# A change to a kernel

A Trainium2 kernel in raw Bass. Each change is traced through the code before it is run; then its result is given, and at the end why.

## The inputs

The reference program's inputs, by name, type and shape:

~~~text
L0_attn_a_x: float32 [4, 2048, 256]
L0_attn_a_W: float32 [256, 256]
L0_attn_a_b: float32 [256]
L0_attn_b_Wq: float32 [1024, 256]
L0_attn_b_bq: float32 [1024]
L0_attn_b_Wk: float32 [1024, 256]
L0_attn_b_bk: float32 [1024]
L0_attn_b_Wv: float32 [1024, 256]
L0_attn_b_bv: float32 [1024]
L0_attn_b_Wo: float32 [256, 1024]
L0_attn_b_bo: float32 [256]
L0_ffn_W_r: float32 [256, 256]
L0_ffn_W_k: float32 [256, 256]
L0_ffn_W_v: float32 [256, 256]
L0_ffn_mu_r: float32 [256]
L0_ffn_mu_k: float32 [256]
~~~

## The kernel

This version passes the check below. Parts that the changes do not touch are left out, as marked.

~~~python
from collections import namedtuple
from contextlib import ExitStack
import concourse.bass as bass
import numpy as np
from concourse import mybir
F32 = mybir.dt.float32
F32R = mybir.dt.float32r
F16 = mybir.dt.float16
BF16 = mybir.dt.bfloat16
U32 = mybir.dt.uint32
U8 = mybir.dt.uint8
ALU = mybir.AluOpType
ACT = mybir.ActivationFunctionType
AX = mybir.AxisListType
P = 128
BATCH, SEQ, C = 4, 2048, 256
NBLK = BATCH * SEQ // P
BPB = SEQ // P
CK = C // P
EPS = 1e-5
HEADS, HD = 16, 64
QKV = HEADS * HD
GROUP = 4
# ... lines 24 to 40 left out
    pool.wait_ge(made, n)
    nc.gpsimd.affine_select(out=tile[:, :], in_=tile[:, :], compare_op=ALU.not_equal, fill=1.0,
                            base=0, pattern=[[-1, P]], channel_multiplier=1).then_inc(made, 1)
FfnStage = namedtuple("FfnStage", "sync gpsimd vector scalar tensor power eps zero ready moved stores CHUNKS SLOTS "
                      "VALUED valued mix_made low_made r_done relu_made act_made gated_made x_made")
AttentionStage = namedtuple("AttentionStage", "sync gpsimd vector scalar tensor STEPS XT_ALL PT_ALL v_done v_low stored "
                            "xt_in q_roped s_done p_low pt_in top_made ctx_made x_made RB")
PREPARED = {"raw": 0, "w_h": 32768, "w_l": 45056, "wo_h": 57344, "wo_l": 61440}
F = 65536
D = F + 118912
PREPARED["w_all"] = D
FIRST = {"x": F, "xn": F + 24576, "behind": F + 32768, "mix": F + 49184, "mix_h": F + 57376, "mix_l0": F + 73760,
         "mix_l1": F + 81952, "relu": F + 90144, "va": F + 90144, "act": F + 94240, "gate": F + 102432,
         "gated": F + 110624, "wa": D, "ba": D + 2048, "w_raw": D + 3072, "vb": D + 7168}
# ... lines 55 to 66 stand in the diff
    def sb(what, shape, dt=F32):
        return stack.enter_context(nc.sbuf_tensor(f"ffn_{what}", shape, dt))
    return (sb("w_h", [P, 2, CK, C], F32R), sb("w_l", [P, 2, CK, C], F32R), sb("w_v", [P, CK, C]),
            sb("mu", [P, 2, CK]), sb("mu_rest", [P, 2, CK]), sb("ident", [P, P]))
def ffn_stage(nc, stack, name, x_in, x_out, tiles, place, banks, first=None, weights=None, value=None, side=None,
              past=None):
    CB = 4
    N = CB * P
    CHUNKS = NBLK // CB
    CPB = CHUNKS // BATCH
    SLOTS = 6
    AHEAD = 4
    R, K = 0, 1
    HIGH, LOW = 0, 1
# ... lines 81 to 94 left out
    def sem(what):
        return stack.enter_context(nc.semaphore(f"{name}_{what}"))
    def sb(what, shape, dt=F32):
        if what in place:
            return nc.alloc_sbuf_tensor_at(f"{name}_{what}", shape, dt, offset=place[what])
        return stack.enter_context(nc.sbuf_tensor(f"{name}_{what}", shape, dt))
# ... lines 101 to 112 left out
    x = sb("x", [P, SLOTS, CB, C])
    xn = sb("xn", [P, 2, CB, C])
    stats = sb("stats", [P, 2, CB, 6])
    mv = sb("mv", [P, 2, CB, 2])
    veps = sb("veps", [P, 2, CB])
    rstd = sb("rstd", [P, 2, CB])
    shift = sb("shift", [P, 2, CB])
# ... lines 120 to 129 left out
    gate = sb("gate", [P, 2, 2, 2 * C])
    gated = sb("gated", [P, 2, 2, 2 * C])
# ... lines 132 to 140 left out
    stats_made = sem("stats_made")
    mv_made = sem("mv_made")
# ... lines 143 to 145 left out
    xn_made = sem("xn_made")
# ... lines 147 to 161 left out
    if weights is not None:
        wr_t, wk_t, wv_t, mu_r, mu_k = weights
        w_raw = sb("w_raw", [P, 2, CK, C])
# ... lines 165 to 167 left out
    if value is not None:
        value_wt, value_b = value
        wa = sb("wa", [P, CK, C])
        ba = sb("ba", [P, C])
        vb = sb("vb", [P, BATCH, C])
        va = sb("va", [BATCH, C])
# ... lines 174 to 195 left out
    def sync(sp):
        need = Need(sp)
        if value is not None:
            sp.dma_start(va[:, :], x_in[1, 0:NBLK:BPB, :]).then_inc(value_in, 16)
        def fetch(c):
            if real(c):
# ... lines 202 to 206 left out
                sp.dma_start(x[:, c % SLOTS, :, :], chunk(x_in, c)).then_inc(moved[c % SLOTS], 16)
# ... lines 208 to 211 left out
        def step(c):
            if value is not None:
                fetch(c + AHEAD)
                store(c - 1)
            else:
                store(c - 1)
                fetch(c + AHEAD)
            if weights is not None and c == -AHEAD:
                for w, ap in ((WR, wr_t), (WK, wk_t)):
                    sp.dma_start(w_raw[:, w, :, :], ap.rearrange("(k p) c -> p k c", p=P)).then_inc(w_in, 16)
                sp.dma_start(w_v[:, :, :], wv_t.rearrange("(k p) c -> p k c", p=P)).then_inc(wv_in, 16)
            if side is not None:
                if c == 0:
                    sp.wait_ge(w_in, 32)
                side.sync(sp, c)
# ... lines 227 to 230 left out
    def gpsimd(pool):
        need = Need(pool)
# ... lines 233 to 244 left out
        def std_of(c):
            if real(c):
                pool.wait_ge(mv_made, c + 1)
                need(xn_made, 2 * (c - 1))
                nc.gpsimd.tensor_tensor(veps[:, c % 2, :], mv[:, c % 2, :, 1], eps[:, :],
                                        ALU.add).then_inc(veps_made, 1)
                pool.wait_ge(veps_made, c + 1)
                nc.gpsimd.tensor_tensor(rstd[:, c % 2, :], veps[:, c % 2, :], power[:, :],
# ... lines 253 to 258 left out
        def take(c, h):
            if real(c):
                pool.wait_ge(moved[c % SLOTS], loads(c))
                pool.wait_ge(vb_made, c // CPB + 1)
                row = vb[:, c // CPB, :].unsqueeze(1).broadcast_to([P, 2, C])
                nc.gpsimd.tensor_tensor(x[:, c % SLOTS, 2 * h:2 * h + 2, :], x[:, c % SLOTS, 2 * h:2 * h + 2, :], row,
                                        ALU.add).then_inc(valued, 1)
        def step(c):
            if value is not None:
                take(c + 3, 0)
                std_of(c + 2)
                take(c + 3, 1)
                add_gated(c - 1, 0)
                add_gated(c - 1, 1)
            else:
                add_gated(c - 2, 1)
                std_of(c + 2)
                add_gated(c - 1, 0)
        return step
    def vector(dve):
        need = Need(dve)
        if value is not None:
            dve.wait_ge(value_in, 16)
            nc.vector.bn_stats(va_moments[:, :], va[:, :]).then_inc(va_stats, 1)
            dve.wait_ge(va_stats, 1)
            nc.vector.bn_aggr(va_mean[:, :], va_moments[:, :]).then_inc(va_mv, 1)
            dve.wait_ge(va_rstd, 1)
            nc.vector.tensor_scalar(va[:, :], va[:, :], va_mean[:, 0:1], va_stds[:, 1:2], ALU.subtract,
                                    ALU.mult).then_inc(va_xn, 1)
        def value_of(b):
            dve.wait_ge(va_done, b + 1)
            nc.vector.tensor_tensor(vb[:, b, :], (v_ps, r_ps)[b // 2][:, b % 2, 0:C], ba[:, :],
# ... lines 291 to 296 left out
        def weights_low():
            dve.wait_ge(w_high, 1)
            nc.vector.tensor_tensor(w_l[:, :, :, :], w_raw[:, :, :, :], w_h[:, :, :, :].bitcast(F32),
                                    ALU.subtract).then_inc(w_low, 1)
        def moments(c):
            if real(c):
                if value is not None:
                    dve.wait_ge(valued, done(c, 1, 2))
                else:
                    dve.wait_ge(moved[c % SLOTS], loads(c))
                need(shift_made, c - 1)
                for j in range(CB):
                    last = nc.vector.bn_stats(stats[:, c % 2, j, :], x[:, c % SLOTS, j, :])
                last.then_inc(stats_made, 1)
                dve.wait_ge(stats_made, c + 1)
                need(rstd_made, c - 1)
                for j in range(CB):
                    last = nc.vector.bn_aggr(mv[:, c % 2, j, :], stats[:, c % 2, j, :])
                last.then_inc(mv_made, 1)
        def shift_of(c):
            if real(c):
                dve.wait_ge(rstd_made, c + 1)
                need(xn_made, 2 * (c - 1))
                nc.vector.scalar_tensor_tensor(shift[:, c % 2, :], mv[:, c % 2, :, 0], -1.0, rstd[:, c % 2, :],
                                               ALU.mult, ALU.mult).then_inc(shift_made, 1)
# ... lines 322 to 333 left out
        def low_of(c, m):
            if real(c):
# ... lines 336 to 341 left out
                nc.vector.tensor_tensor(mix_l[c % 2][:, m, :, :], mix[:, m, :, :],
                                        mix_h[:, c % 2, m, :, :].bitcast(F32),
                                        ALU.subtract).then_inc(low_made, 1)
# ... lines 345 to 351 left out
        def step(c):
            low_of(c, K)
            if value is not None:
                shift_of(c + 2)
                low_of(c, R)
                gate_value(c - 1, 0)
                gate_value(c - 1, 1)
                moments(c + 3)
                mixed(c + 1, R, 0)
                mixed(c + 1, K, 1)
                mixed(c + 1, K, 0)
                mixed(c + 1, R, 1)
                if c == -2:
                    weights_low()
                    for b in range(1, BATCH):
                        value_of(b)
            else:
                gate_value(c - 2, 1)
                moments(c + 2)
                low_of(c, R)
                mixed(c + 1, K, 1)
                gate_value(c - 1, 0)
                shift_of(c + 2)
                mixed(c + 1, K, 0)
                mixed(c + 1, R, 0)
                mixed(c + 1, R, 1)
            if side is not None:
                side.vector(dve, c)
        def opening(residual):
# ... lines 381 to 384 left out
            moments(1)
            shift_of(1)
            moments(2)
# ... lines 388 to 391 left out
            shift_of(2)
        return step, moments, shift_of, opening
    def scalar(act_e):
        need = Need(act_e)
        def edge(c):
            if real(c) and c % 2 == 0:
# ... lines 398 to 400 left out
                if c % CPB == 0:
                    act_e.wait_ge(first.ready if first is not None else ready, 3)
                    nc.scalar.activation(behind[:, :, :, 0:1], zero[:, :, :, :], ACT.Copy).then_inc(edge_made, 1)
                else:
                    act_e.wait_ge(behind_made, done(c - 1, 3, 4))
                    nc.scalar.activation(behind[:, :, :, 0:1], behind[:, :, :, 2 * N:2 * N + 1],
                                         ACT.Copy).then_inc(edge_made, 1)
# ... lines 408 to 413 left out
        if value is not None:
            edge(0)
            act_e.wait_ge(va_t, 1)
            nc.scalar.activation(mix[:, 0, :, :].rearrange("p k (b t) -> p k b t", b=BATCH),
                                 t_ps[:, :, 0:BATCH].unsqueeze(3).broadcast_to([P, CK, BATCH, P]),
                                 ACT.Copy).then_inc(va_xt, 1)
        if weights is not None:
            act_e.wait_ge(w_in, 32)
            nc.scalar.activation(w_h[:, :, :, :], w_raw[:, :, :, :], ACT.Copy).then_inc(w_high, 1)
        if weights is not None:
            act_e.wait_ge(rest_made, 1)
        def behind_of(c, m, k):
            if real(c):
# ... lines 427 to 433 left out
                nc.scalar.activation(behind[:, m, k, at:at + N], t_ps[:, k, :], ACT.Copy,
                                     scale=mu_rest[:, m, k:k + 1]).then_inc(behind_made, 1)
        def high_of(c, m):
            if real(c):
# ... lines 438 to 442 left out
                nc.scalar.activation(mix_h[:, c % 2, m, :, :], mix[:, m, :, :], ACT.Copy).then_inc(high_made, 1)
        def normalize(c, part):
            if real(c):
                act_e.wait_ge(shift_made, c + 1)
                need(t_done, turned(c - 2, 0))
                if past is not None and c == 0:
                    act_e.wait_ge(past.v_done[1], past.STEPS)
                if value is not None and c == 0:
                    act_e.wait_ge(va_t, 1)
                for j in (2 * part, 2 * part + 1):
                    last = nc.scalar.activation(xn[:, c % 2, j, :], x[:, c % SLOTS, j, :], ACT.Identity,
                                                bias=shift[:, c % 2, j:j + 1], scale=rstd[:, c % 2, j:j + 1])
                last.then_inc(xn_made, 1)
# ... lines 456 to 473 left out
        def step(c):
            if value is not None:
                square_of(c, 1)
                square_of(c, 0)
                normalize(c + 2, 0)
                normalize(c + 2, 1)
                high_of(c + 1, K)
                high_of(c + 1, R)
                sigmoid_of(c, 0)
                if c != -2:
                    edge(c + 2)
                behind_of(c + 2, K, 1)
                sigmoid_of(c, 1)
                behind_of(c + 2, R, 1)
                behind_of(c + 2, K, 0)
                if side is not None:
                    side.scalar(act_e, c)
                relu_of(c + 1, 1)
                behind_of(c + 2, R, 0)
                relu_of(c + 1, 0)
            else:
                normalize(c + 2, 0)
                high_of(c + 1, K)
                sigmoid_of(c, 1)
                normalize(c + 2, 1)
                high_of(c + 1, R)
                relu_of(c + 1, 0)
                edge(c + 2)
                behind_of(c + 2, R, 1)
                sigmoid_of(c, 0)
                behind_of(c + 2, K, 1)
                relu_of(c + 1, 1)
                behind_of(c + 2, R, 0)
                behind_of(c + 2, K, 0)
                square_of(c + 1, 0)
                square_of(c + 1, 1)
        def early(context_high):
            normalize(0, 0)
            normalize(0, 1)
# ... lines 513 to 518 left out
        def opening():
            high_of(0, K)
            high_of(0, R)
            normalize(1, 0)
            normalize(1, 1)
# ... lines 524 to 532 left out
    def tensor(pe):
        need = Need(pe)
# ... lines 535 to 537 left out
        if value is not None:
# ... lines 539 to 544 left out
            for b in range(BATCH):
                for k in range(CK):
                    last = nc.tensor.matmul((v_ps, r_ps)[b // 2][:, b % 2, 0:C],
# ... lines 548 to 550 left out
        def transposes(c, k):
            if real(c):
                if past is not None and c == 0:
                    pe.wait_ge(past.v_low[0], past.STEPS)
                pe.wait_ge(xn_made, 2 * (c + 1))
# ... lines 556 to 576 left out
        def receptance(c, h):
            if real(c):
                pe.wait_ge(low_made, done(c, MATRIX_NTH[R], 2))
                need(gate_made, gated_by(c - 1, h))
                for j in range(2):
                    t = (2 * h + j) * P
                    for n, (wp, xp) in enumerate(TERMS):
                        for k in range(CK):
                            last = nc.tensor.matmul(
                                r_ps[:, h, j * C:(j + 1) * C],
# ... lines 587 to 589 left out
        def values(c, h):
            if real(c):
# ... lines 592 to 598 left out
                for j in range(2):
                    t = (2 * h + j) * P
                    for k in range(CK):
                        last = nc.tensor.matmul(v_ps[:, h, j * C:(j + 1) * C], act[:, c % 2, k, t:t + P],
                                                w_v[:, k, :], start=k == 0, stop=k == CK - 1)
                last.then_inc(v_done, 1)
        def step(c):
            values(c - 1, 0)
            if value is not None:
                transposes(c + 1, 1)
                transposes(c + 1, 0)
                values(c - 1, 1)
                keys_of(c, 1)
                keys_of(c, 0)
                receptance(c, 0)
                receptance(c, 1)
            else:
                keys_of(c, 0)
                transposes(c + 1, 1)
                keys_of(c, 1)
                transposes(c + 1, 0)
                receptance(c, 1)
                receptance(c, 0)
                values(c - 1, 1)
# ... lines 623 to 638 left out
class Prepared:
    QN, KN, VN, ON = range(4)
    def __init__(self, nc, stack, place, wq_t, wk_t, wv_t, wo_t, bq, bk):
        def sb(what, shape, dt=F32):
            if what in place:
                return nc.alloc_sbuf_tensor_at(f"pre_{what}", shape, dt, offset=place[what])
            return stack.enter_context(nc.sbuf_tensor(f"pre_{what}", shape, dt))
        def sem(what):
            return stack.enter_context(nc.semaphore(f"pre_{what}"))
# ... lines 648 to 653 left out
        self.wo_h = sb("wo_h", [P, QKV // P, C], F16)
        self.wo_l = sb("wo_l", [P, QKV // P, C], F16)
        self.bias = sb("bias", [P, 2, QKV // P])
# ... lines 657 to 676 left out
    def sync(self, sp, c):
        if c == 0:
# ... lines 679 to 681 left out
            for n, ap in enumerate(self.bias_sources):
                sp.dma_start(self.bias[:, n, :], ap).then_inc(self.raw_in, 16)
# ... lines 684 to 696 left out
    def vector(self, dve, c):
# ... lines 698 to 703 left out
        if c == self.MAX_AT[-1]:
            nc.vector.tensor_reduce(self.b_max[:, :], self.bias[:, :, :], AX.X, ALU.max,
# ... lines 706 to 709 left out
        if c == self.SCALE_AT:
# ... lines 711 to 725 left out
            nc.vector.tensor_scalar(self.bias[:, 0, :], self.bias[:, 0, :], w_up[:, 0:1], None, ALU.mult)
            nc.vector.tensor_scalar(self.bias[:, 1, :], self.bias[:, 1, :], w_up[:, 1:2], None, ALU.mult)
            nc.vector.scalar_tensor_tensor(self.s_scale[:, :], w_pow[:, 0:1], -SCALE, w_pow[:, 1:2], ALU.mult, ALU.mult)
            nc.vector.tensor_tensor(self.o_down[:, :], w_pow[:, 2:3], w_pow[:, 3:4], ALU.mult)
        if c - 1 in self.CAST_AT:
# ... lines 731 to 733 left out
            nc.vector.scalar_tensor_tensor(low, raw, w_up_of(self, n), high, ALU.mult,
                                           ALU.subtract).then_inc(self.w_low, 1)
    def scalar(self, act, c):
        if c in self.CAST_AT:
# ... lines 738 to 740 left out
            self.nc.scalar.activation(high, raw, ACT.Copy, scale=w_up_of(self, n)).then_inc(self.w_high, 1)
def w_up_of(prepared, n):
    return prepared.w_up[:, n:n + 1]
def attention_stage(nc, stack, x_in, x_out, place, banks, pre, past, bv, bo, cos, sin):
    SB = 4
    NS = NBLK // SB
    SPB = SEQ // (SB * P)
# ... lines 748 to 753 left out
    SLOTS = NG + 2 * SB
    HB = 4
    RB = 4
    def sem(what):
        return stack.enter_context(nc.semaphore(f"at_{what}"))
    def sb(what, shape, dt=F32):
        if what in place:
            return nc.alloc_sbuf_tensor_at(f"at_{what}", shape, dt, offset=place[what])
        return stack.enter_context(nc.sbuf_tensor(f"at_{what}", shape, dt))
    w = (pre.w_h, pre.w_l)
    wo = (pre.wo_h, pre.wo_l)
    bias = pre.bias
    ct = pre.raw[:, :, :].rearrange("p a b -> p (a b)").bitcast(F16).rearrange(
        "p (r g e b a t) -> p r g e b a t", r=2, g=NG, e=2, b=SB, a=2)
    bv_cols = sb("bv_cols", [P, WCOLS])
    out_bias = sb("out_bias", [P, C])
# ... lines 770 to 776 stand in the diff
    rstd = sb("rstd", [P, SB])
    shift = sb("shift", [P, SB])
    power = sb("power", [P, SB])
    eps = sb("eps", [P, SB])
    x_halves = sb("x_halves", [P, 2, SB, C], F16)
    xt = sb("xt", [P, 2, 2, SB, CK, P], F16)
    x_res = sb("x_res", [P, RB, C])
    k_first = sb("k_first", [P, SB * P])
    q_first = sb("q_first", [P, SB * P])
    k_by = sb("k_by", [P, 4, SB * P])
    q_by = sb("q_by", [P, 4, SB * P])
    qt = sb("qt", [P, 2, 2, SB * P])
    kt = sb("kt", [P, 2, SLOTS, P])
    v_h = sb("v_h", [P, SLOTS, GROUP, VE], F16)
    v_l = sb("v_l", [P, SLOTS, GROUP, HD], F16)
    prob = sb("prob", [P, 2, GROUP, 2 * P])
    top = sb("top", [P, 2, GROUP])
    halves = sb("halves", [P, HB, 2, GROUP, 2 * P], F16)
    pt = sb("pt", [P, 2, 2, GROUP, 2, P], F16)
    inv = sb("inv", [P, GROUP, 1])
    ctx = sb("ctx", [P, 2, SB, GROUP * HD])
    c_halves = sb("c_halves", [P, 2, SB, GROUP * HD], F16)
    bv_wide = sb("bv_wide", [P, WCOLS, P])
    s_ps, pr_ps, c_ps, o_ps = banks
    made = sem("made")
    const_in = sem("const_in")
    bv_made = sem("bv_made")
# ... lines 804 to 810 stand in the diff
    stats_made = sem("stats_made")
    mv_made = sem("mv_made")
    veps_made = sem("veps_made")
    rstd_made = sem("rstd_made")
    shift_made = sem("shift_made")
    xn_made = sem("xn_made")
    x_high = sem("x_high")
    x_low = sem("x_low")
    xt_in = [sem("xt_in0"), sem("xt_in1")]
    k_done = [sem("k_first_done"), sem("k_second_done")]
    q_done = [sem("q_first_done"), sem("q_second_done")]
    v_done = [sem("v_first_done"), sem("v_second_done")]
    k_copied = sem("k_copied")
    q_copied = sem("q_copied")
# ... lines 825 to 847 left out
    def step(t):
        return 0 <= t < STEPS
    def big(S):
        return 0 <= S < NS
# ... lines 852 to 866 left out
    def turned_of(n, alone):
        rows_of = pt[:, n % 2, :, :, :, :].rearrange("p e h s t -> p (e h s) t")
# ... lines 869 to 872 left out
        return sum(1 for before in range(t + 1) if before // NG % SPB != SPB - 1)
    def valued(t, b):
        return 3 * (t % 2) + b if b < SB - 1 else 6 + t % 6
# ... lines 876 to 878 left out
    def own(t, b):
        return NG + SB * (t % 2) + b
    def sync(sp):
        need = Need(sp)
        def turn_p(t, b):
            if step(t):
                n = 4 * t + b
                sp.wait_ge(p_low, n + 1)
                need(pv_done, n - 1)
                if n < 2:
                    sp.wait_ge(past.x_made, 2 * past.CHUNKS)
                sp.dma_start(turned_of(n, alone(t, b)), halves_of(n, alone(t, b)).rearrange("p e h k -> p (e h k)"),
                             transpose=True).then_inc(pt_in[n % 2], 16)
        def turn_context(t):
            if step(t):
                sp.wait_ge(ct_low, t + 1)
                need(o_done, SB * (t // NG - 1))
                sp.dma_start(ct[:, t // NG % 2, t % NG, :, :, :, :].rearrange("p e b a t -> p (e b a) t"),
                             c_halves[:, :, :, :].rearrange("p e b c -> p (e b c)"),
# ... lines 898 to 917 stand in the diff
                    need(q_made[n], NG * (S - 1))
                    need(k_made[n], NG * (S - 1))
                at = SB * P * (S % SPB)
                for e, table in enumerate((cos, sin)):
                    sp.dma_start(tables[:, S % 2, e, :], table[:, at:at + SB * P]).then_inc(tab_in[S % 2], 16)
        def load_residual(i):
            if step(i):
                need(stored[i % RB], 16 * (i // RB))
                if i < RB:
                    sp.wait_ge(past.low_made, 2 * past.CHUNKS)
                sp.dma_start(x_res[:, i % RB, :], x_in[:, i, :]).then_inc(res_in[i % RB], 16)
        def store(i):
            if step(i):
                sp.wait_ge(x_made, i + 1)
# ... lines 932 to 944 stand in the diff
            store(t - 6)
            if g == 0 and S >= 0:
# ... lines 947 to 956 stand in the diff
        def key_product(t, n):
            if step(t):
                r = t // NG % 2
                pool.wait_ge(tab_in[r], tab_ready(t // NG))
                pool.wait_ge(k_copied, t + 1)
                need(k_roped[n // 2], t)
                nc.gpsimd.tensor_tensor(k_by[:, n, :], k_first[:, :], tables[:, r, n // 3, :],
                                        ALU.mult).then_inc(k_made[n], 1)
        def query_product(t, n):
            if step(t):
                r = t // NG % 2
                pool.wait_ge(tab_in[r], tab_ready(t // NG))
                pool.wait_ge(q_copied, t + 1)
                need(q_roped[n // 2], t)
                nc.gpsimd.tensor_tensor(q_by[:, n, :], q_first[:, :], tables[:, r, n // 3, :],
                                        ALU.mult).then_inc(q_made[n], 1)
        def key(t, half):
            if step(t):
                pool.wait_ge(k_made[2 * half], t + 1)
                pool.wait_ge(k_made[2 * half + 1], t + 1)
                need(s_done, 2 * t - 2)
                need(k_carried, carried(t - 2))
                nc.gpsimd.tensor_tensor(kt[:, half, own(t, 0):own(t, 0) + SB, :].rearrange("p s t -> p (s t)"),
                                        k_by[:, 2 * half, :], k_by[:, 2 * half + 1, :],
                                        (ALU.subtract, ALU.add)[half]).then_inc(k_roped[half], 1)
        def query(t, half):
            if step(t):
                pool.wait_ge(q_made[2 * half], t + 1)
                pool.wait_ge(q_made[2 * half + 1], t + 1)
                need(s_done, 2 * t - 2)
                nc.gpsimd.tensor_tensor(qt[:, t % 2, half, :], q_by[:, 2 * half, :], q_by[:, 2 * half + 1, :],
# ... lines 988 to 998 stand in the diff
        def context_low(t):
            if step(t):
                pool.wait_ge(ct_high, t + 1)
                nc.gpsimd.tensor_tensor(c_halves[:, 1, :, :], ctx[:, t % 2, :, :], c_halves[:, 0, :, :],
                                        ALU.subtract).then_inc(ct_low, 1)
        def bias_rows(i):
            if step(i):
                pool.wait_ge(res_in[i % RB], 16 * (i // RB + 1))
                if i == 0:
                    pool.wait_ge(out_bias_made, 1)
                nc.gpsimd.tensor_tensor(x_res[:, i % RB, :], x_res[:, i % RB, :], out_bias[:, :],
                                        ALU.add).then_inc(bias_added, 1)
        def opening():
            nc.gpsimd.memset(power[:, :], -0.5)
            nc.gpsimd.memset(eps[:, :], EPS).then_inc(made, 1)
            pool.wait_ge(past.valued, past.VALUED)
            nc.gpsimd.memset(masks[:, :], 0.0).then_inc(made, 1)
            pool.wait_ge(made, 2)
            beyond = dict(compare_op=ALU.is_ge, fill=MASKED, base=0, pattern=[[1, P]], channel_multiplier=-1)
            until = dict(compare_op=ALU.is_ge, fill=MASKED, base=0, pattern=[[-1, P]], channel_multiplier=1)
            for half, rule in enumerate((beyond, until)):
                part = masks[:, half * P:(half + 1) * P]
                nc.gpsimd.affine_select(out=part, in_=part, **rule).then_inc(made, 1)
            nc.gpsimd.memset(neg_eye[:, :], 0.0).then_inc(made, 1)
            pool.wait_ge(made, EYE_MADE - 1)
            nc.gpsimd.affine_select(out=neg_eye[:, :], in_=neg_eye[:, :], compare_op=ALU.not_equal, fill=-1.0, base=0,
                                    pattern=[[-1, P]], channel_multiplier=1).then_inc(made, 1)
        def first_std():
            inverse_std(0)
        def set_ones():
            pool.wait_ge(past.r_done, 2 * past.CHUNKS)
            nc.gpsimd.memset(v_h[:, :, :, HD:VE], 1.0).then_inc(made, 1)
# ... lines 1031 to 1036 stand in the diff
            after_p_low(t, 0)
            key(t + 1, 1)
# ... lines 1039 to 1046 stand in the diff
            bias_rows(t - 4)
        return opening, first_std, set_ones, at_step
    def vector(dve):
        need = Need(dve)
        def tops(t, b):
            if step(t):
                n = 4 * t + b
                dve.wait_ge(s_done, n // 2 + 1)
                need(p_low, n - 1)
                if n < 2:
                    dve.wait_ge(past.r_done, 2 * past.CHUNKS)
                low = keys_from(t, b)
                for h in range(GROUP):
                    last = nc.vector.tensor_tensor_reduce(
                        out=prob[:, n % 2, h, low:2 * P], in0=s_ps[:, h, n % 2 * 2 * P + low:(n % 2 + 1) * 2 * P],
                        in1=masks[:, low:2 * P], scale=pre.s_scale[:, :], scalar=3e38, op0=ALU.add, op1=ALU.min,
                        accum_out=top[:, n % 2, h:h + 1])
                last.then_inc(top_made, 1)
        def p_low_of(t, b):
            if step(t):
                n = 4 * t + b
                dve.wait_ge(p_high, n + 1)
                parts = halves_of(n, alone(t, b))
                nc.vector.tensor_tensor(parts[:, 1, :, :], prob[:, n % 2, :, keys_from(t, b):2 * P], parts[:, 0, :, :],
                                        ALU.subtract).then_inc(p_low, 1)
        def context(t, b):
            if step(t):
                n = 4 * t + b
                dve.wait_ge(pv_done, n + 1)
                src = c_ps[:, 0:GROUP * VE].rearrange("p (h d) -> p h d", d=VE)
                nc.vector.reciprocal(inv[:, :, :], src[:, :, HD:VE]).then_inc(inv_made, 1)
                dve.wait_ge(inv_made, n + 1)
                need(ct_low, t - 1)
                if t < 2:
                    for c in (14, 15):
                        dve.wait_ge(past.moved[c % past.SLOTS], past.stores(c))
# ... lines 1083 to 1109 stand in the diff
                dve.wait_ge(o_done, i + 1)
                dve.wait_ge(bias_added, i + 1)
                nc.vector.scalar_tensor_tensor(x_res[:, i % RB, :], out_bank(i)[:, 0:C], pre.o_down[:, :],
                                               x_res[:, i % RB, :], ALU.mult, ALU.add).then_inc(x_made, 1)
        def key_product(t, n):
            if step(t):
                r, g = t // NG % 2, t % NG
                dve.wait_ge(tab_in[r], tab_ready(t // NG))
                dve.wait_ge(k_done[1], t + 1)
                need(k_roped[n // 2], t)
                nc.vector.scalar_tensor_tensor(k_by[:, n, :], pr_ps[:, 1, :], bias[:, 1, 2 * g + 1:2 * g + 2],
                                               tables[:, r, n % 2, :], ALU.add, ALU.mult).then_inc(k_made[n], 1)
        def query_product(t, n):
            if step(t):
                r, g = t // NG % 2, t % NG
                dve.wait_ge(tab_in[r], tab_ready(t // NG))
                dve.wait_ge(q_done[1], t + 1)
                need(q_roped[n // 2], t)
# ... lines 1128 to 1139 stand in the diff
            nc.vector.tensor_copy(bv_wide[:, :, :], bv_cols[:, :].unsqueeze(2).broadcast_to([P, WCOLS, P]))\
                .then_inc(bv_made, 1)
        def output_bias():
            dve.wait_ge(ob_done, 1)
            nc.vector.tensor_tensor(out_bias[:, :], c_ps[:, 0:C], out_bias[:, :], ALU.add).then_inc(out_bias_made, 1)
        def at_step(t):
            S, g = divmod(t, NG)
            tops(t, 0)
            tops(t, 1)
            query_product(t + 1, 2)
# ... lines 1150 to 1173 stand in the diff
            tops(t, 0)
            tops(t, 1)
            context(t - 1, 1)
            p_low_of(t, 0)
            tops(t, 2)
            context(t - 1, 2)
            p_low_of(t, 1)
            tops(t, 3)
            context(t - 1, 3)
            p_low_of(t, 2)
            context(t, 0)
            p_low_of(t, 3)
            context(t, 1)
            residual(t - 5)
# ... lines 1188 to 1193 left out
    def scalar(act):
        need = Need(act)
        def exponentials(t, b):
            if step(t):
                n = 4 * t + b
                act.wait_ge(top_made, n + 1)
                for h in range(GROUP):
                    at = prob[:, n % 2, h, keys_from(t, b):2 * P]
                    last = nc.scalar.activation(at, at, ACT.Exp, bias=top[:, n % 2, h:h + 1], scale=-1.0)
                last.then_inc(p_made, 1)
        def p_high_of(t, b):
            if step(t):
# ... lines 1206 to 1208 left out
                nc.scalar.activation(halves_of(n, alone(t, b))[:, 0, :, :], prob[:, n % 2, :, keys_from(t, b):2 * P],
                                     ACT.Copy).then_inc(p_high, 1)
        def v_high_of(t, half):
            if step(t):
# ... lines 1213 to 1215 left out
                nc.scalar.activation(v_h[:, at, :, 0:HD],
                                     pr_ps[:, half, :].rearrange("p (b h d) -> p b h d", b=2, d=HD),
                                     ACT.Copy).then_inc(v_high[half], 1)
        def v_low_of(t, half):
            if step(t):
# ... lines 1221 to 1223 left out
                nc.scalar.activation(v_l[:, pair_of(t, half), :, :],
                                     pr_ps[:, half, :].rearrange("p (b h d) -> p b h d", b=2, d=HD),
                                     ACT.Copy).then_inc(v_low[half], 1)
        def carry_keys(t):
            if step(t) and carried(t) > carried(t - 1):
# ... lines 1229 to 1231 left out
                nc.scalar.activation(kt[:, :, t % NG, :], kt[:, :, own(t, SB - 1), :], ACT.Copy)\
                    .then_inc(k_carried, 1)
        def context_high(t):
            if step(t):
# ... lines 1236 to 1239 left out
                nc.scalar.activation(c_halves[:, 0, :, :], ctx[:, t % 2, :, :], ACT.Copy).then_inc(ct_high, 1)
        def key_copy(t):
            if step(t):
                g = t % NG
                act.wait_ge(k_done[0], t + 1)
                need(k_made[0], t)
                need(k_made[3], t)
                nc.scalar.activation(k_first[:, :], pr_ps[:, 0, :], ACT.Identity,
                                     bias=bias[:, 1, 2 * g:2 * g + 1]).then_inc(k_copied, 1)
        def query_copy(t):
            if step(t):
                g = t % NG
                act.wait_ge(q_done[0], t + 1)
                need(q_made[0], t)
# ... lines 1254 to 1276 stand in the diff
            p_high_of(t, 0)
            query_copy(t + 1)
            carry_keys(t - 1)
            exponentials(t, 1)
            p_high_of(t, 1)
            exponentials(t, 2)
            p_high_of(t, 2)
            v_high_of(t + 1, 1)
            v_high_of(t + 1, 0)
# ... lines 1286 to 1297 stand in the diff
        need = Need(pe)
        def bias_product():
            pe.wait_ge(bv_made, 1)
            pe.wait_ge(past.relu_made, 2 * past.CHUNKS)
            for a in range(WCOLS):
                last = nc.tensor.matmul(c_ps[:, 0:C], bv_wide[:, a, :], pre.raw[:, 3, a * C:(a + 1) * C],
                                        start=a == 0, stop=a == WCOLS - 1)
            last.then_inc(ob_done, 1)
            pe.wait_ge(past.mix_made, 4 * past.CHUNKS)
            pe.wait_ge(pre.w_low, 4)
        def project(r, col, half, done):
            at = col + half * P
            for n, (xp, wp) in enumerate(TERMS):
                for k in range(CK):
                    last = nc.tensor.matmul(pr_ps[:, half, :].rearrange("p (b t) -> p b t", b=SB),
# ... lines 1313 to 1315 left out
        def values(t, half):
            if step(t):
# ... lines 1318 to 1323 left out
                for blk in range(2):
                    for n, (xp, wp) in enumerate(TERMS):
                        for k in range(CK):
                            last = nc.tensor.matmul(
                                pr_ps[:, half, blk * 2 * P:(blk + 1) * 2 * P], xt[:, r, xp, 2 * half + blk, k, :],
                                w[wp][:, k, VC + g * 2 * P:VC + (g + 1) * 2 * P],
                                start=blk == 0 and n == 0 and k == 0, stop=False, skip_group_check=True)
                last.then_inc(v_done[half], 1)
        def values_rest(t, half):
            if step(t):
# ... lines 1334 to 1336 left out
                for blk in range(2):
                    last = nc.tensor.matmul(
                        pr_ps[:, half, blk * 2 * P:(blk + 1) * 2 * P].rearrange("p (h d) -> p h d", d=HD),
                        neg_eye[:, :], v_h[:, valued(t, 2 * half + blk), :, 0:HD], start=False, stop=blk == 1,
# ... lines 1341 to 1357 left out
        def values_product(t, b):
            if step(t):
# ... lines 1360 to 1366 left out
                slots = (valued(t, b),) if alone(t, b) else (valued(t, b - 1) if b else valued(t - NG, SB - 1), valued(t, b))
# ... lines 1368 to 1376 left out
        def output(i):
            if step(i):
# ... lines 1379 to 1384 left out
                for n, (xp, wp) in enumerate(TERMS):
                    for a in range(WCOLS):
                        last = nc.tensor.matmul(o_ps[:, 0:C], ct[:, r, a // 2, xp, b, a % 2, :], wo[wp][:, a, :],
# ... lines 1388 to 1449 left out
def build(nc, x, wa_t, ba, wq_t, bq, wk_t, bk, wv_t, bv, wo_t, bo, wr_t, wkk_t, wvv_t, mu_r, mu_k, cos, sin, out):
    x1 = nc.dram_tensor("x_after_ffn", (P, NBLK, C), F32, kind="Internal").ap()
    x2 = nc.dram_tensor("x_after_attention", (P, NBLK, C), F32, kind="Internal").ap()
    with ExitStack() as stack:
        tiles = ffn_constants(nc, stack)
        arena = stack.enter_context(nc.sbuf_tensor("arena", [P, ARENA], U8))
        low = nc.sbuf_base - ARENA
# ... lines 1457 to 1524 left out
        def _(dve):
# ... lines 1526 to 1528 left out
            f2, moments, shift_of, f2_opening = ffn2.vector(dve)
# ... lines 1530 to 1544 left out
            last_step(moments, shift_of)
# ... lines 1546 to 1588 left out
def kernel(**inputs):
# ... lines 1590 to 1596 left out
    arrays = {
        "x": lay(a["L0_attn_a_x"].reshape(NBLK, P, C).transpose(1, 0, 2)),
# ... lines 1599 to 1610 left out
    out = nc.dram_tensor("out_x", (P, NBLK, C), _mybir.dt.float32, kind="ExternalOutput").ap()
# ... lines 1612 to 1614 left out
    return lay(got.transpose(1, 0, 2)).reshape(BATCH, SEQ, C)
~~~

## The check

Each version is built for the chip and then run in the instruction-level simulator with its race detector on. The run must end, and the outputs must be finite and agree with the reference within bounds. A version can fail by a data race, a semaphore race, a deadlock, NaN or inf, wrong values, a read of memory that it has not written, or a refusal by the build. The simulator fills memory that was never written with NaN and refuses most reads of bytes that still belong to an earlier tile.

## Change 1, to the kernel above

~~~diff
--- before.py
+++ after.py
@@ -55,12 +55,12 @@
 ATTENTION = {"xt": F, "ctx": F + 8192, "x_ln": F + 16384, "x_halves": F + 20480, "qt": F + 24576, "k_by": F + 32768,
              "q_by": F + 40960, "k_first": F + 49184, "q_first": F + 51232, "bv_wide": F + 49184, "x_res": F + 53280,
              "kt": F + 57376, "prob": F + 69664, "v_h": F + 77856, "v_l": F + 84096, "halves": F + 90240,
-             "pt": F + 106624, "c_halves": F + 114816, "tables": D, "masks": D + 8192, "neg_eye": D + 9216, "rows": D + 10240,
-             "bias_parts": D + 10496, "out_bias": D + 11008}
+             "pt": F + 106624, "c_halves": F + 114816, "tables": D, "masks": D + 8192, "neg_eye": D + 9216,
+             "out_bias": D + 10240}
 SECOND = {"x": PREPARED["w_h"], "xn": F, "mix": F + 16384, "mix_l1": F + 24576, "behind": F + 32768,
           "mix_h": F + 57376, "relu": F + 73760, "mix_l0": D, "act": F + 90240, "gate": F + 98432,
           "gated": PREPARED["raw"]}
-ARENA = D + 12032
+ARENA = D + 11264
 def placed(offsets, low):
     return {name: low + offset for name, offset in offsets.items()}
 def ffn_constants(nc, stack):
@@ -770,7 +770,7 @@
     masks = sb("masks", [P, 2 * P])
     neg_eye = sb("neg_eye", [P, P], F16)
     tables = sb("tables", [P, 2, 2, SB * P])
-    x_ln = sb("x_ln", [P, SB, C])
+    x_ln = (sb("x_ln", [P, SB, C]), sb("x_ln_odd", [P, SB, C]))
     stats = sb("stats", [P, SB, 6])
     mv = sb("mv", [P, SB, 2])
     veps = sb("veps", [P, SB])
@@ -804,7 +804,7 @@
     ob_done = sem("ob_done")
     out_bias_made = sem("out_bias_made")
     bias_added = sem("bias_added")
-    ln_in = sem("ln_in")
+    ln_in = [sem(f"ln_in{blk}") for blk in range(SB)]
     tab_in = [sem("tab_in0"), sem("tab_in1")]
     res_in = [sem(f"res_in{r}") for r in range(RB)]
     stored = [sem(f"stored{r}") for r in range(RB)]
@@ -898,20 +898,21 @@
                              transpose=True).then_inc(ct_in, 16)
         def turn_x(S):
             if big(S):
-                sp.wait_ge(x_low, S + 1)
+                sp.wait_ge(x_low, SB * (S + 1))
                 need(v_done[1], NG * (S - 1))
                 if S < 2:
                     sp.wait_ge(past.moved[S], past.stores(S + 2 * past.SLOTS))
                 sp.dma_start(xt[:, S % 2, :, :, :, :].rearrange("p e b k t -> p (e b k) t"),
                              x_halves[:, :, :, :].rearrange("p e b c -> p (e b c)"),
                              transpose=True).then_inc(xt_in[S % 2], 16)
-        def load_x(S):
-            if big(S):
-                need(x_low, S)
+        def load_x(n):
+            if step(n):
+                S, blk = divmod(n, SB)
+                need(x_low, n - 2 * SB + 1)
                 sp.wait_ge(past.moved[S % past.SLOTS], past.stores(S))
                 if S == 0:
                     sp.wait_ge(past.moved[4], past.stores(10))
-                sp.dma_start(x_ln[:, :, :], x_in[:, SB * S:SB * (S + 1), :]).then_inc(ln_in, 16)
+                sp.dma_start(x_ln[S % 2][:, blk, :], x_in[:, n, :]).then_inc(ln_in[blk], 16)
         def load_tables(S):
             if big(S):
                 for n in range(4):
@@ -932,13 +933,16 @@
                 sp.dma_start(x_out[:, i, :], x_res[:, i % RB, :]).then_inc(stored[i % RB], 16)
         def opening():
             sp.wait_ge(past.valued, past.VALUED)
-            load_x(0)
+            for n in range(SB + 1):
+                load_x(n)
             load_tables(0)
             sp.dma_start(bv_cols[:, :], bv).then_inc(const_in, 16)
             sp.dma_start(out_bias[:, :], bo.partition_broadcast(P)).then_inc(const_in, 16)
         def at_step(t):
             S, g = divmod(t, NG)
             turn_p(t - 1, 3)
+            if g == 0:
+                turn_x(S + 1)
             turn_context(t - 2)
             turn_p(t, 0)
             load_residual(t - 4)
@@ -947,10 +951,7 @@
                 load_tables(S + 1)
             turn_p(t, 1)
             turn_p(t, 2)
-            if g == 0:
-                turn_x(S + 1)
-            if g == 3:
-                load_x(S + 3)
+            load_x(t + 13)
         return opening, at_step
     def gpsimd(pool):
         need = Need(pool)
@@ -988,11 +989,17 @@
                                         (ALU.subtract, ALU.add)[half]).then_inc(q_roped[half], 1)
         def inverse_std(S):
             if big(S):
-                pool.wait_ge(mv_made, 2 * (S + 1))
-                need(xn_made, S)
+                pool.wait_ge(mv_made, SB * (S + 1))
+                need(xn_made, SB * S)
                 nc.gpsimd.tensor_tensor(veps[:, :], mv[:, :, 1], eps[:, :], ALU.add).then_inc(veps_made, 1)
                 pool.wait_ge(veps_made, S + 1)
                 nc.gpsimd.tensor_tensor(rstd[:, :], veps[:, :], power[:, :], ALU.pow).then_inc(rstd_made, 1)
+        def x_low_of(n):
+            if step(n):
+                S, blk = divmod(n, SB)
+                pool.wait_ge(x_high, n + 1)
+                nc.gpsimd.tensor_tensor(x_halves[:, 1, blk, :], x_ln[S % 2][:, blk, :], x_halves[:, 0, blk, :],
+                                        ALU.subtract).then_inc(x_low, 1)
         def after_p_low(t, b):
             if step(t):
                 pool.wait_ge(p_low, 4 * t + b + 1)
@@ -1031,6 +1038,10 @@
         def at_step(t):
             S, g = divmod(t, NG)
             after_p_low(t - 1, 3)
+            if t + 7 >= SB:
+                x_low_of(t + 7)
+            if g == 0 and S > -2:
+                inverse_std(S + 2)
             context_low(t - 2)
             key_product(t + 1, 0)
             key_product(t + 1, 3)
@@ -1039,8 +1050,6 @@
             query_product(t + 1, 0)
             after_p_low(t, 1)
             query_product(t + 1, 3)
-            if g == 3 and S > -2:
-                inverse_std(S + 2)
             key(t + 1, 0)
             query(t + 1, 1)
             query(t + 1, 0)
@@ -1083,27 +1092,25 @@
                 nc.vector.tensor_tensor(ctx[:, t % 2, b, :].rearrange("p (h d) -> p h d", d=HD),
                                         src[:, :, 0:HD], inv[:, :, :].broadcast_to([P, GROUP, HD]),
                                         ALU.mult).then_inc(ctx_made, 1)
-        def moments(S, part):
-            if big(S):
-                dve.wait_ge(ln_in, 16 * (S + 1))
-                for blk in (2 * part, 2 * part + 1):
-                    last = nc.vector.bn_stats(stats[:, blk, :], x_ln[:, blk, :])
-                last.then_inc(stats_made, 1)
-                dve.wait_ge(stats_made, 2 * S + part + 1)
+        def moments(n):
+            if step(n):
+                S, blk = divmod(n, SB)
+                dve.wait_ge(ln_in[blk], 16 * (S + 1))
+                nc.vector.bn_stats(stats[:, blk, :], x_ln[S % 2][:, blk, :]).then_inc(stats_made, 1)
+                dve.wait_ge(stats_made, n + 1)
                 need(rstd_made, S)
-                for blk in (2 * part, 2 * part + 1):
-                    last = nc.vector.bn_aggr(mv[:, blk, :], stats[:, blk, :])
-                last.then_inc(mv_made, 1)
+                nc.vector.bn_aggr(mv[:, blk, :], stats[:, blk, :]).then_inc(mv_made, 1)
         def shift_of(S):
             if big(S):
                 dve.wait_ge(rstd_made, S + 1)
-                need(xn_made, S)
+                need(xn_made, SB * S)
                 nc.vector.scalar_tensor_tensor(shift[:, :], mv[:, :, 0], -1.0, rstd[:, :], ALU.mult,
                                                ALU.mult).then_inc(shift_made, 1)
-        def x_low_of(S):
-            if big(S):
-                dve.wait_ge(x_high, S + 1)
-                nc.vector.tensor_tensor(x_halves[:, 1, :, :], x_ln[:, :, :], x_halves[:, 0, :, :],
+        def x_low_of(n):
+            if step(n):
+                S, blk = divmod(n, SB)
+                dve.wait_ge(x_high, n + 1)
+                nc.vector.tensor_tensor(x_halves[:, 1, blk, :], x_ln[S % 2][:, blk, :], x_halves[:, 0, blk, :],
                                         ALU.subtract).then_inc(x_low, 1)
         def residual(i):
             if step(i):
@@ -1128,12 +1135,13 @@
                 nc.vector.scalar_tensor_tensor(q_by[:, n, :], pr_ps[:, 1, :], bias[:, 0, 2 * g + 1:2 * g + 2],
                                                tables[:, r, n % 2, :], ALU.add, ALU.mult).then_inc(q_made[n], 1)
         def first_moments():
-            moments(0, 0)
-            moments(0, 1)
+            for n in range(SB):
+                moments(n)
         def first_shift():
             shift_of(0)
         def first_low():
-            x_low_of(0)
+            for n in range(SB):
+                x_low_of(n)
         def wide_bias():
             dve.wait_ge(const_in, 32)
             dve.wait_ge(past.low_made, 2 * past.CHUNKS)
@@ -1150,24 +1158,19 @@
             context(t - 1, 1)
             query_product(t + 1, 1)
             p_low_of(t, 0)
-            if g == 1 and S > -2:
-                moments(S + 2, 0)
             tops(t, 2)
             context(t - 1, 2)
             p_low_of(t, 1)
-            if g == 3 and S > -2:
-                moments(S + 2, 1)
             tops(t, 3)
             context(t - 1, 3)
-            if g == 3 and S > -2:
-                shift_of(S + 2)
             p_low_of(t, 2)
             residual(t - 5)
+            if g == 0 and S > -2:
+                shift_of(S + 2)
+            moments(t + 12)
             context(t, 0)
             key_product(t + 2, 1)
             key_product(t + 2, 2)
-            if g == 3 and S > -2:
-                x_low_of(S + 2)
             p_low_of(t, 3)
         def last_step(next_moments, next_shift):
             t = STEPS - 1
@@ -1254,23 +1257,25 @@
                 need(q_made[3], t)
                 nc.scalar.activation(q_first[:, :], pr_ps[:, 0, :], ACT.Identity,
                                      bias=bias[:, 0, 2 * g:2 * g + 1]).then_inc(q_copied, 1)
-        def normalize(S):
-            if big(S):
+        def normalize(n):
+            if step(n):
+                S, blk = divmod(n, SB)
                 act.wait_ge(shift_made, S + 1)
-                for blk in range(SB):
-                    last = nc.scalar.activation(x_ln[:, blk, :], x_ln[:, blk, :], ACT.Identity,
-                                                bias=shift[:, blk:blk + 1], scale=rstd[:, blk:blk + 1])
-                last.then_inc(xn_made, 1)
-        def x_high_of(S):
-            if big(S):
-                act.wait_ge(xn_made, S + 1)
+                nc.scalar.activation(x_ln[S % 2][:, blk, :], x_ln[S % 2][:, blk, :], ACT.Identity,
+                                     bias=shift[:, blk:blk + 1], scale=rstd[:, blk:blk + 1]).then_inc(xn_made, 1)
+        def x_high_of(n):
+            if step(n):
+                S, blk = divmod(n, SB)
+                act.wait_ge(xn_made, n + 1)
                 need(xt_in[(S - 1) % 2], xt_ready(S - 1))
                 if S == 0:
                     act.wait_ge(past.moved[5], past.stores(11))
-                nc.scalar.activation(x_halves[:, 0, :, :], x_ln[:, :, :], ACT.Copy).then_inc(x_high, 1)
+                nc.scalar.activation(x_halves[:, 0, blk, :], x_ln[S % 2][:, blk, :], ACT.Copy).then_inc(x_high, 1)
         def first_rows():
-            normalize(0)
-            x_high_of(0)
+            for n in range(SB):
+                normalize(n)
+            for n in range(SB):
+                x_high_of(n)
         def at_step(t):
             S, g = divmod(t, NG)
             exponentials(t, 0)
@@ -1286,12 +1291,11 @@
             exponentials(t, 3)
             v_low_of(t + 1, 1)
             v_low_of(t + 1, 0)
-            if g == 3 and S > -2:
-                normalize(S + 2)
-            if g == 3 and S > -2:
-                x_high_of(S + 2)
             p_high_of(t, 3)
             context_high(t - 1)
+            if t + 8 >= SB:
+                normalize(t + 8)
+                x_high_of(t + 8)
             key_copy(t + 2)
         return first_rows, context_high, at_step
     def tensor(pe):
~~~

### Trace

1. The hunks, in order.
 - ATTENTION and ARENA: `rows` and `bias_parts` leave the map, `out_bias` moves from D+11008 to D+10240, and ARENA shrinks by 768 bytes.
 - `x_ln` becomes a pair. `x_ln_odd` has no place entry, so it is a stack allocation of 4096 bytes.
 - `ln_in` becomes four semaphores, indexed by blk.
 - sync: `turn_x` waits on a finer count and moves earlier. `load_x` goes per block, with five calls in the opening and then `load_x(t + 13)`.
 - gpsimd: `inverse_std` has new counts and a new position, and `x_low_of` is new there.
 - vector: `moments`, `shift_of` and `x_low_of` go per block or change counts. Only the first four `x_low_of` blocks stay on this engine.
 - scalar: `normalize` and `x_high_of` go per block.

2. Memory map. `out_bias` is 1024 bytes at D+10240..11264, which ends exactly at ARENA. `neg_eye` ends at D+9472. FIRST `vb` covers D+7168..11264, so `out_bias` lies on its fourth row. Could the DMA overwrite a `vb` row still in use? The sync opening has `sp.wait_ge(past.valued, past.VALUED)` before it, and `take` is the reader that increments `valued`. That wait closes it.

3. Space. ARENA is 65536+118912+11264 = 195712. The constants add 4096+4096+2048+512+32 = 10784, and `x_ln_odd` adds 4096, for 210592. The Trainium skill gives about 208 KiB usable, 212992, so about 2400 bytes remain for the small stack tensors. The printed ones are stats, mv and similar, at 32 to 192 bytes each. Several are in left-out lines, so the total cannot be completed, but nothing printed exceeds the margin.

4. `x_ln` reuse. `load_x(n)` overwrites the buffer of n-8. Its `need(x_low, n - 2 * SB + 1)` asks for n-7 increments, which means `x_low_of(n-8)` has finished. For n=8 that is 1, and for n=63 it is 56. Each `x_low` follows `x_high`, which follows `xn_made`, so all readers are covered.

5. `x_low` is now incremented by two engines. Can gpsimd's block 4 count before the vector engine's block 3? `x_low_of(4)` waits for `x_high` 5, and `x_high_of(4)` needs `xt_in[0]` from `turn_x(0)`. That transfer waits for `sp.wait_ge(x_low, SB * (S + 1))`, which is 4. The handover is ordered.

6. Statistics. At t=0, `shift_of(2)` precedes `moments(12)` on the vector queue, and `moments(12)` waits for `stats_made` 13, its own `bn_stats`, ahead of `bn_aggr`, so the mean is read before block 12 overwrites `mv[:, 0]`. `need(rstd_made, 3)` covers the variance read by `inverse_std(2)`. `inverse_std(2)` waits for `mv_made` 12 and `xn_made` 8. Block 7 is normalized at scalar step -1, so these are reachable. The last block, 63, is loaded at t=50, measured at 51, normalized at 55 and subtracted at 56.

7. `turn_x(S + 1)` now comes ahead of `turn_p(t, 0)`. Could values of the old group still read `xt`? At t=4 it waits for `v_done[1]` at 4. `turn_p(3, 3)` before it waits for `p_low` 16, which follows the scores of step 3. The tensor step order is left out, but `v_high_of(t + 1, 1)` and `v_high_of(t + 1, 0)` in scalar step t consume the values of t+1 one step ahead. Nothing printed opposes the move.

8. Range of t. `load_x(t + 13)` after opening loads 0..4, and `moments(t + 12)` after 0..3, both require a first t of -8. The loop bounds are left out. The old guards `S > -2` at g==1 are meaningful only if t=-7 is visited, which agrees with a start at -8.

9. `ln_in[blk]` in the prologue. The opening runs `for n in range(SB + 1): load_x(n)`.
 - n=0 gives S=0, blk=0: it waits on `moved[0]` and `moved[4]`, then adds 16 to `ln_in[0]`.
 - n=1, 2 and 3 add 16 to `ln_in[1]`, `[2]` and `[3]`.
 - n=4 gives S=1, blk=0: `need(x_low, -3)` holds nothing back. Its only real wait is `moved[1]` at `stores(1)`, and then it adds 16 to `ln_in[0]` again.
 
 Does anything make block 4 wait for block 0 to land? No wait on `ln_in` or on any consumer of block 0 stands between them. `moments(0)` waits for `dve.wait_ge(ln_in[blk], 16 * (S + 1))`, which is 16 on `ln_in[0]`. Both transfers are in flight and can each supply part or all of those 16.

10. Does one queue order the two completions? The Trainium skill's DMA page says completion is not FIFO per issuing engine. It also says that two DMAs in flight sharing one semaphore can pass the earlier wait before the earlier data has fully landed, and it asks for one semaphore per in-flight slot. There are eight in-flight slots (2 buffers by 4 blocks) and only four semaphores. The suspicion stands.

11. Next, the loads at t=-8..-6. `load_x(5)`, `(6)` and `(7)` have needs of -2, -1 and 0, which by themselves do not hold them behind loads 1, 2 and 3 on `ln_in[1..3]`. `turn_p` is inactive at negative t and adds no wait. `load_x(8)` at t=-5 needs `x_low` 1. That follows `shift_of(0)` and all four first moments, so block 0 is settled by then. Is block 4 settled when block 8 shares `ln_in[0]`? `x_low` 1 does not show that `moments(4)` has finished, so this pair is loose too.

12. The steady state is better. At t=10, `load_x(23)` follows `turn_p(10, 2)`, which waits for `p_low` 43. On the vector queue that increment comes after `moments(21)` at step 9, whose predecessors include the wait for block 19. So loads 19 and 23 are ordered, and the fault is confined to the prologue.

13. Other new accesses. The gpsimd subtraction takes SBUF operands in F32 and F16, the same kinds as `context_low`, with no PSUM. FFN2 reuses `x_ln` for `mix`. Its first normalize waits for `past.v_done[1]`, which follows the last `turn_x` and so `x_low` 64. Neither adds a fault.

14. Weighing. Buffer reuse and progress appear sound on the printed lines, and space is tight but plausible. The fault met first is the pair of loads 0 and 4 on `ln_in[0]`. It is structural on every run, because nothing orders their increments against the wait for 16. The memory race on block 0 follows from the same gap, but the ambiguous wait is the primary form. The forecast is a semaphore race.

Verdict before the run: it fails with a semaphore race (chance of passing: 13 in 100).

### Result

The version failed with a semaphore race.

~~~text
SemaphoreRace: DVE (I-5895) waits for semaphore $159 at_ln_in0 >= 16, which can be met by SP (I-175) (incremented it to 16) and also by SP (I-186) (incremented it to 32): on hardware the wait may pass after either.
~~~

## Trying a fix

Steps 9 to 11 found it: SP I-175 and I-186 are loads 0 and 4 on `at_ln_in0`, and DVE I-5895 is `moments(0)`, waiting for 16. Each load must follow the landing of its semaphore's previous load; a wait inside `load_x` covers all four residues.

~~~diff
--- before.py
+++ after.py
@@ -910,4 +910,5 @@
                 S, blk = divmod(n, SB)
                 need(x_low, n - 2 * SB + 1)
+                need(ln_in[blk], 16 * S)
                 sp.wait_ge(past.moved[S % past.SLOTS], past.stores(S))
                 if S == 0:
~~~

Load 4 is issued only after load 0 has given its full 16, so its increment is ordered after those that `moments(0)` counts; later loads on each semaphore chain alike, loads 4 and 8 included. The wait depends only on a transfer already issued, so it adds no deadlock, semaphore or byte. Left-out loop bounds, the tight stack space and a race hidden behind this one remain the risks, and they weigh less than the closed fault. Chance of passing: 82 in 100.

The patched version passed the check.

The pass confirms the cause and the patch for the checker; the patched version was not run on a chip. The patch cures the fault: every load now follows the landing of its semaphore's previous one. It gives up the flight of any load beside its semaphore's previous one, such as load 4 beside load 0, and the table and constant loads of the opening queue behind load 4's wait. Eight semaphores, one per buffer and block, would keep that overlap only if the kernel can still allocate four more; that version was not run.

## Why change 1 failed

The rule comes from the Trainium skill's DMA page: a count on a shared semaphore shows a landing only if no other DMA in flight can fill it. Before the change there was one load per `S`, and `need(x_low, S)` held it until the earlier group had been measured and subtracted. A chip could be harmed too: `bn_stats` may read block 0 before it has landed.

The trace in hindsight. The cause was right: steps 9 and 10 decided it.

Step 3 is false in "at 32 to 192 bytes each": the attention stage's `rstd`, `shift`, `power` and `eps`, `[P, SB]` in F32, take 16 bytes. Its sum of 210592 and margin of 2400 recount correctly.

Step 8 rested on left-out loop bounds; the pass supports a start at -8, since only t=-8 measures block 4. Steps 3 and 7 also leaned on left-out lines. The pass of the patched version settles the space doubt and, for the checker, the earlier `turn_x`.

Step 11's looser pair, loads 4 and 8, is real in the code. The patched version closes it: load 8 there needs `ln_in[0]` at 32.

To carry over. When one DMA load is split into per-block loads and prefetched deeper, compare the loads in flight with the semaphores. For each pair sharing one, unless the reader waits for their total as it does for 32 on `const_in`, find the wait that holds the later issue until the earlier load's full count has arrived, starting with the prologue, where reuse counts are zero or negative.
